# A change to a kernel

A Trainium2 kernel in raw Bass. Each change is traced through the code before it is run; then its result is given, and at the end why.

## The inputs

From the reference program:

~~~python
kernel_name = 'mk_gnn_preln_d2_gnn_r8_20d13c'
~~~

The reference program's inputs, by name, type and shape:

~~~text
x: float32 [1250, 512]
src: int32 [20000]
dst: int32 [20000]
L0_gnn_norm1_g: float32 [512]
L0_gnn_norm1_b: float32 [512]
L0_gnn_norm2_g: float32 [512]
L0_gnn_norm2_b: float32 [512]
L0_gnn_W_conv: float32 [512, 512]
L0_gnn_b_conv: float32 [512]
L0_gnn_Wq: float32 [512, 512]
L0_gnn_Wk: float32 [512, 512]
L0_gnn_Wv: float32 [512, 512]
L0_gnn_Wo: float32 [512, 512]
L0_gnn_proj: float32 [256, 64]
L1_gnn_eps: float32 []
L1_gnn_W1: float32 [512, 1024]
L1_gnn_b1: float32 [1024]
L1_gnn_g1: float32 [1024]
L1_gnn_be1: float32 [1024]
L1_gnn_W2: float32 [1024, 512]
L1_gnn_b2: float32 [512]
L1_gnn_g2: float32 [512]
L1_gnn_be2: float32 [512]
~~~

## The kernel

This version passes the check below. Parts that the changes do not touch are left out, as marked.

~~~python
from contextlib import ExitStack
import concourse.bass as bass
from concourse import mybir
F32 = mybir.dt.float32
F32R = mybir.dt.float32r
F16 = mybir.dt.float16
F8 = mybir.dt.float8e4
I32 = mybir.dt.int32
U8 = mybir.dt.uint8
ALU = mybir.AluOpType
ACT = mybir.ActivationFunctionType
AX = mybir.AxisListType
P = 128
KIB = 1024
N, D, HID, E = 1250, 512, 1024, 20000
HEADS, DH, M, MAXN = 8, 64, 256, 256
LN_EPS = BN_EPS = 1e-5
KEPS = 1e-6
T = 10
L = N // T
FB = D // P
# ... lines 22 to 25 left out
Q = 4
W = 50
NW = N // W
# ... lines 29 to 39 left out
NPAR = sum(n for _, n in PARAMS)
PAR0 = {}
# ... lines 42 to 53 stand in the diff
        if c + 1 < NC:
            out += [("A", f, c + 1) for f in range(FB)]
        out += [("C", f, c) for f in range(FB)]
    return out
# ... lines 58 to 63 stand in the diff
        place[name] = (bank, used[bank])
# ... lines 65 to 72 stand in the diff
        take(f"B{f}{c}", n)
    for i in range(T):
# ... lines 75 to 91 left out
PLACE = plan_banks()
W1_AT = (3, 7)
OUT_TILES = [(0, 4), (4, 8), (8, 10)]
class Own:
    def __init__(self, eng, sem):
        self.eng, self.sem, self.n = eng, sem, 0
    def mark(self, ins):
        self.n += 1
        ins.then_inc(self.sem, 1)
        return self.n
    def after(self, n):
        self.eng.wait_ge(self.sem, n)
    def step(self, ins):
        self.after(self.mark(ins))
def gnn_kernel(nc, x, src, dst, params, eps, w_conv, wq, wk, wv, wo, proj, w1, w2, out):
    with ExitStack() as ctx:
        sems = {}
        def sem(name):
            if name not in sems:
                sems[name] = ctx.enter_context(nc.semaphore(name))
            return sems[name]
        def place(name, shape, dt, kib):
            pad = nc.sbuf_tensor(name + "_at", [P, int(kib * KIB)], U8)
            pad.__enter__()
            it = nc.sbuf_tensor(name, shape, dt)
            t = it.__enter__()
            it.__exit__(None, None, None)
            pad.__exit__(None, None, None)
            return t
# ... lines 121 to 124 left out
        ident = place("ident", [P, P], F32, 4.5)
# ... lines 126 to 147 left out
        bn_t = place("bn_t", [P, HB], F32, 87.125)
# ... lines 149 to 155 stand in the diff
        nbq = place("nbq", [P, HEADS, 2], F32, 87.5625)
        qmax = place("qmax", [P, HEADS, 2], F32, 87.625)
        zden = place("zden", [P, 2, 4], F32, 87.6875)
        diag = place("diag", [P, 2, HEADS, 2], F32, 87.75)
# ... lines 160 to 162 left out
        hh = place("hh", [L, T, D], F16, 45)
        hl = place("hl", [L, T, D], F16, 55)
        hT = place("hT", [P, FB, N], F32, 65)
        S = place("S", [CH, P, NCH + G], F16, 88)
        ring = place("ring", [CH, G, CODES], F16, 130)
        tqk = place("tqk", [P, 2, FB, MAXN], F32, 138)
        sq = place("sq", [P, 2, FB, MAXN], F32, 146)
        wA = place("wA", [P, FB, D], F32, 154)
        wB = place("wB", [P, FB, D], F32, 162)
        vaug = place("vaug", [P, 2, HEADS, DH + 1], F32, 170)
        attn = place("attn", [P, 2, D], F32, 174.25)
        attnT = place("attnT", [P, FB, MAXN], F32, 178.25)
        HR = 7
        hring = place("hring", [L, HR, D], F32, 182.25)
        x_in = place("x_in", [L, 8, D], F32, 138)
        x_in2 = place("x_in2", [L, 2, D], F32, 174.25)
        def x_tile(i):
            return x_in[:, i, :] if i < 8 else x_in2[:, i - 8, :]
        edge = place("edge", [P, 2, 2, CH], I32, 196.25)
        quo = place("quo", [P, 2, 2, CH], I32, 198.25)
        code_r = place("code_r", [P, 3, 2, CH], F32, 200.25)
        kf = place("kf", [P, 4, 2, M], F32, 182.25)
        qf = place("qf", [P, 2, 2, M], F32, 190.25)
        qfT = place("qfT", [P, 2, 2, MAXN], F32, 194.25)
        kv = place("kv", [P, HEADS, 2, DH + 1], F32, 198.25)
        projT = place("projT", [P, M], F32, 203.25)
# ... lines 189 to 199 left out
        wc_hi = place("wc_hi", [P, FB, D], F32R, 182.25)
        wc_lo = place("wc_lo", [P, FB, D], F32R, 190.25)
# ... lines 202 to 216 left out
        full = [sem(f"full{i}") for i in range(8)]
        free = [sem(f"free{i}") for i in range(8)]
        def open_group(eng, name):
            bank, turn = PLACE[name]
            if turn:
                eng.wait_ge(free[bank], turn)
            return banks[bank]
        def close_group(ins, name):
            ins.then_inc(full[PLACE[name][0]], 1)
        def read_group(eng, name):
            bank, turn = PLACE[name]
            eng.wait_ge(full[bank], turn + 1)
# ... lines 229 to 234 stand in the diff
        out_t = out.rearrange("(t l) d -> l t d", l=L)
# ... lines 236 to 241 stand in the diff
        def _(sp):
            for a, d in enumerate((dst_t, src_t)):
                sp.dma_start(edge[:, a, 0, :], d[0:P, :]).then_inc(sem("d_edge"), 16)
# ... lines 245 to 261 stand in the diff
                sp.dma_start(x1[:, 5 * half:5 * half + 5, :],
                             x_t[5 * half:5 * half + 5].rearrange("t l d -> l t d")).then_inc(sem(f"d_x1{half}"), 16)
            sp.wait_ge(full[PLACE["C32"][0]], PLACE["C32"][1] + 1)
            sp.dma_start(w1_s[:], w_t(w1)[:, 0:2, :]).then_inc(sem("d_w1"), 16)
            sp.wait_ge(sem("s_w1"), 1)
            sp.dma_start(w1_s[:], w_t(w1)[:, 2:4, :]).then_inc(sem("d_w1"), 16)
            sp.wait_ge(sem("s_w1"), 2)
            for f in range(FB):
                if f == 1:
                    sp.wait_ge(sem("s_x1h"), T)
                    sp.wait_ge(sem("s_hlb"), T)
                    sp.wait_ge(full[PLACE["g9"][0]], PLACE["g9"][1] + 1)
                if f == 2:
                    sp.wait_ge(full[PLACE["Z72"][0]], PLACE["Z72"][1] + 1)
                sp.dma_start(w2_s[f][:], w_t(w2)[:, :, f * P:(f + 1) * P]).then_inc(sem(f"d_w2{f}"), 16)
            for f in range(FB - 1):
                sp.wait_ge(sem("s_out"), 3 * (f + 1))
                sp.dma_start(out_t[:, :, f * P:(f + 1) * P], x1[:, :, f * P:(f + 1) * P])\
                  .then_inc(sem("d_out"), 16)
            for j, (t0, t1) in enumerate(OUT_TILES):
                sp.wait_ge(sem("s_out"), 3 * (FB - 1) + j + 1)
                sp.dma_start(out_t[:, t0:t1, (FB - 1) * P:], x1[:, t0:t1, (FB - 1) * P:]).then_inc(sem("d_out"), 16)
            sp.wait_ge(sem("d_out"), 16 * (FB - 1 + len(OUT_TILES)))
        @block.gpsimd
        def _(pool):
# ... lines 287 to 309 left out
            pool.memset(half2[0:DH, 0:1], 0.5).then_inc(c, 1)
            pool.wait_ge(c, NCONST - 1)
            pool.memset(half2[DH:P, 1:2], 0.5).then_inc(c, 1)
            pool.wait_ge(c, NCONST)
            pool.memset(vaug[:, :, :, DH:], 1.0).then_inc(sem("s_vones"), 1)
# ... lines 315 to 317 left out
            def row_scales(i, n, done):
# ... lines 319 to 321 left out
                pool.tensor_scalar(b, ln_tmp[:, 1, i:i + n], -1.0, None, ALU.mult).then_inc(done, 1)
            def batch_scales(k, n, g, b, done):
# ... lines 324 to 327 left out
                pool.tensor_tensor(t, b, bn_tmp[:, 0, k:k + n], ALU.subtract).then_inc(done, 1)
            def low_rows(i):
                pool.wait_ge(sem("s_hh"), i + 1)
                pool.tensor_tensor(hl[:, i, :], hring[:, i % HR, :], hh[:, i, :], ALU.subtract)\
                    .then_inc(sem("s_hl"), 1)
# ... lines 333 to 369 stand in the diff
                    c0, w = COLS[ci]
# ... lines 371 to 377 left out
            def add_rows(i):
                pool.wait_ge(sem("s_hb"), i + 1)
                pool.wait_ge(sem("s_hhb"), i + 1)
                pool.tensor_tensor(x1[:, i, :], x1[:, i, :], hring1[:, i % 3, :], ALU.add).then_inc(sem("s_x1h"), 1)
# ... lines 382 to 408 left out
            for f in range(FB):
                pool.wait_ge(sem("s_mvu"), f + 1)
# ... lines 411 to 416 stand in the diff
            for a in range(2):
                act.dma_start(proj_d[:, :, a * DH:(a + 1) * DH], proj.rearrange("(a p) d -> p a d", p=P))\
                   .then_inc(sem("d_par"), 16)
            act.dma_start(eps_col[:], eps.broadcast_to([P, 1])).then_inc(sem("d_par"), 16)
            def copy(o, i, scale=1.0):
                return act.activation(o, i, ACT.Copy, scale=scale)
            def rows_T(i):
# ... lines 424 to 429 stand in the diff
                if i >= HR:
                    act.wait_ge(sem("s_hl"), i - HR + 1)
# ... lines 432 to 439 stand in the diff
                    rows_T(int(name[2]))
                elif name == "PT":
# ... lines 442 to 444 left out
                elif name[0] == "V":
                    nt = int(name[1])
# ... lines 447 to 449 left out
                elif name in ("Q0", "Q1", "K0", "K1"):
                    a, f = "QK".index(name[0]), 2 * int(name[1])
# ... lines 452 to 507 stand in the diff
                    c0, w = COLS[ci]
                    act.wait_ge(sem("s_agf"), n + 1)
                    copy(agg_hi[:, f, c0:c0 + w], aggf[:, n % 4, 0:w]).then_inc(sem("s_agh"), 1)
# ... lines 511 to 521 left out
            for i in range(T):
                act.wait_ge(sem("s_rsb"), i + 1)
                if i >= 3:
                    act.wait_ge(sem("s_x1h"), i - 2)
                    act.wait_ge(sem("s_hlb"), i - 2)
                    act.wait_ge(full[7], PLACE[f"g{i - 3}"][1] + 1)
                act.activation(hring1[:, i % 3, :], x1[:, i, :], ACT.Relu,
                               bias=ln_b[:, i:i + 1], scale=ln_s[:, i:i + 1]).then_inc(sem("s_hb"), 1)
                act.activation(hh[:, i, :], x1[:, i, :], ACT.Relu,
                               bias=ln_b[:, i:i + 1], scale=ln_s[:, i:i + 1]).then_inc(sem("s_hhb"), 1)
# ... lines 532 to 581 left out
            def u_norm(f):
# ... lines 583 to 585 left out
                for t0, t1 in OUT_TILES:
                    act.activation(orr[:, f % 2, t0 * L:t1 * L], ur[:, f % 2, t0 * L:t1 * L], ACT.Relu,
                                   bias=bn_t[:, f:f + 1], scale=bn_s[:, f:f + 1]).then_inc(sem("s_o"), 1)
# ... lines 589 to 599 left out
        def _(dve):
# ... lines 601 to 612 left out
            def row_stats(i):
                dve.wait_ge(sem(f"d_x{i // 2}"), 16)
                own.step(dve.bn_stats(st_row[:, i % 2, :], x_tile(i)))
# ... lines 616 to 623 stand in the diff
            n_slo = dve.tensor_copy(slo[:, 0:NCH], ps[0:CH, NCH:2 * NCH])
            free_group(n_slo, "codes")
# ... lines 626 to 630 left out
            dve.wait_ge(free[PLACE["ranges"][0]], PLACE["ranges"][1] + 1)
# ... lines 632 to 638 left out
            dve.sem_inc(sem("s_ranges"), 1)
            dve.tensor_tensor(rng_f[:, 3:4], rng_f[:, 2:3], rng_f[:, 1:2], ALU.subtract).then_inc(sem("s_span"), 1)
# ... lines 641 to 643 left out
            dve.wait_ge(free[PLACE["codes"][0]], PLACE["codes"][1] + 1)
# ... lines 645 to 648 left out
                free_group(dve.tensor_reduce(most[:], ps[0:1, 0:NW], AX.X, ALU.max), "SPAN")
            def attention(name):
                if name == "SPAN":
                    span()
                elif name == "DG":
                    ps = read_group(dve, name)
# ... lines 655 to 674 stand in the diff
                    z = zden[:, :, :].rearrange("p a (h n) -> p a h n", h=2)
                    own.step(dve.tensor_scalar(z[:, 0], ps[:, :, :, DH], KEPS, None, ALU.add))
                    own.step(dve.reciprocal(z[:, 1], z[:, 0]))
                    for h in range(2):
                        o = attn[:, :, (2 * g + h) * DH:(2 * g + h + 1) * DH]
                        zz = zden[:, 1, 2 * h:2 * h + 2].unsqueeze(2).broadcast_to([P, 2, DH])
                        ins = dve.tensor_tensor(o, ps[:, h, :, 0:DH], zz, ALU.mult)
                    free_group(ins, name)
# ... lines 683 to 689 stand in the diff
                    n_deg[0] = own.mark(dve.reciprocal(rdb[:, c0:c0 + w], rdb[:, c0:c0 + w]))
                    dve.sem_inc(free[PLACE[name][0]], 1)
                elif name[:2] == "WO":
# ... lines 693 to 703 left out
                    dve.sem_inc(free[PLACE[name][0]], 1)
# ... lines 705 to 716 left out
            def low_counts(t):
                if t == 1:
                    dve.wait_ge(sem("s_atlo0"), 1)
                with dve.If_lt(big_r, span_r):
                    if t < 1:
                        dve.wait_ge(sem("s_atlo0"), 1)
                    dve.wait_ge(sem("s_at"), t + 1)
                    dve.tensor_tensor(ATlo[:, :, t * W:(t + 1) * W],
                                      banks[t % 2][0:L, 0:CODES].rearrange("p (a b) -> p a b", a=T),
                                      AT[:, :, t * W:(t + 1) * W], ALU.subtract, saturate=False)\
                       .then_inc(sem("s_lo"), 1)
                with dve.Else():
                    dve.sem_inc(sem("s_lo"), 1)
            for t in range(NW):
                dve.load([lo_r, hi_r], ranges[t:t + 1, :])
                lo, hi = dve.snap(lo_r, min_val=0, max_val=NCH - 1), dve.snap(hi_r, min_val=1, max_val=NCH)
                dve.reg_add(need_r, hi_r, G - 1)
# ... lines 734 to 741 left out
                with dve.Fori(lo, hi, G) as i:
                    for j in range(G):
                        if j % Q == 0:
                            dve.reg_add(taken, taken, Q)
                            dve.wait_ge(sem("s_slot"), dve.snap(taken, min_val=Q, max_val=1 << 20))
                        ins = dve.tensor_scalar(ring[:, j, :], iota_code[0:CH], code[:, bass.ds(i + j, 1)],
                                                float(-CODES * t), ALU.subtract, ALU.is_equal)
                        if j % Q == Q - 1:
                            ins.then_inc(sem("s_hot"), 1)
# ... lines 751 to 757 stand in the diff
                    if not 0 <= n < FB * NC:
                        continue
                    f, ci = divmod(n, NC)
                    if n == 0:
                        for i in range(T):
                            dve.wait_ge(free[PLACE[f"hT{i}"][0]], PLACE[f"hT{i}"][1] + 1)
                    c0, w = COLS[ci]
                    own.mark(feature_stats(f, ci, hT[:, f, c0:c0 + w]))
                if t == STATS_AT + FB * NC // 2:
                    own.after(own.n)
                    for f in range(FB):
# ... lines 769 to 780 stand in the diff
            n = 0
            def finish_agg():
                f, ci, k, mark = pend.pop(0)
# ... lines 784 to 787 left out
                dve.scalar_tensor_tensor(aggf[:, k % 4, 0:w], indb[:, c0:c0 + w], bn_t[:, f:f + 1],
                                         tmpr[:, k % 2, 0:w], ALU.mult, ALU.add).then_inc(sem("s_agf"), 1)
            for kind, f, ci in CONV:
                c0, w = COLS[ci]
                name = f"{kind}{f}{ci}"
                if kind == "A":
# ... lines 794 to 796 left out
                    mark = own.mark(dve.scalar_tensor_tensor(tmpr[:, n % 2, 0:w], ps[:, 0:w], bn_s[:, f:f + 1],
# ... lines 798 to 801 left out
                    dve.sem_inc(free[PLACE[name][0]], 1)
# ... lines 803 to 858 left out
            def z_stats(b, ci):
                c0, w = COLS[ci]
                bank, turn = PLACE[f"Z{b}{ci}"]
# ... lines 862 to 897 left out
            for f in range(FB):
                for ci in range(NC):
                    c0, w = COLS[ci]
                    bank, turn = PLACE[f"U{f}{ci}"]
# ... lines 902 to 912 left out
        def _(pe):
            def mm(o, l, r, start, stop):
                return pe.matmul(o, l, r, start=start, stop=stop, skip_group_check=True)
# ... lines 916 to 930 left out
            def turn_rows(i, rows, slots, h_done, name):
# ... lines 932 to 935 left out
                close_group(ins, name)
            hT_ready = [False]
            def released(name):
                bank, turn = PLACE[name]
                pe.wait_ge(free[bank], turn + 1)
            def attention(name):
                if name == "SPAN":
                    pe.wait_ge(sem("s_span"), 1)
                    close_group(mm(open_group(pe, name)[0:1, 0:NW], rng_f[:, 3:4], ident[0:NW, 0:NW], True, True), name)
# ... lines 945 to 952 left out
                if name == "PT":
                    pe.wait_ge(sem("d_par"), 64)
                    ps = open_group(pe, name)
                    for a in range(2):
                        pe.transpose(ps[:, a * P:(a + 1) * P], proj_d[:, a, :], ident[:])
# ... lines 958 to 969 stand in the diff
                        f = 2 * int(name[1]) + j
# ... lines 971 to 973 left out
                elif name[0] == "D" and name != "DG":
                    c0, w = COLS[int(name[1])]
                    windows = -(-(c0 + w) // W)
                    pe.wait_ge(sem("s_at"), windows)
                    pe.wait_ge(sem("s_lo"), windows)
                    if name == "D0":
                        released("SPAN")
                        pe.load([most_r], most[0:1, 0:1])
                    ps = open_group(pe, name)
                    ins = accumulate([(ps[:, 0:w], [(ones16[0:L, :], AT[:, k, c0:c0 + w]) for k in range(T)],
                                       [(ones16[0:L, :], ATlo[:, k, c0:c0 + w]) for k in range(T)])])[0]
                elif name == "DG":
# ... lines 986 to 988 left out
                    for a in range(2):
                        for f in range(FB):
                            for n in range(2):
# ... lines 992 to 1006 stand in the diff
                        h = 2 * g + j
                        for m in range(2):
                            for n in range(2):
# ... lines 1010 to 1026 stand in the diff
                        for n in range(2):
                            for m in range(2):
                                ins = mm(ps[:, j, n, :], qfT[:, h % 2, m, n * P:(n + 1) * P], kv[:, h, m, :],
                                         m == 0, m == 1)
                elif name[:2] == "AT":
                    nt = int(name[2])
                    released("O3")
                    ps = open_group(pe, name)
# ... lines 1035 to 1048 stand in the diff
                for ps, pairs, _ in groups:
                    mm(ps, *pairs[0], True, False)
# ... lines 1051 to 1067 left out
            pe.sem_inc(sem("s_slot"), G)
            rest_r = pe.alloc_register("further_chunks_pe")
            def count_body(ps, i, opens):
                for j in range(G):
# ... lines 1072 to 1074 left out
                    ins = mm(ps[:, 0:CODES], S[:, :, bass.ds(i + j, 1)].rearrange("e l c -> e (l c)"),
                             ring[:, j, :], opens and j == 0, False)
# ... lines 1077 to 1082 stand in the diff
                    pe.wait_ge(sem("s_at"), t - 1)
                    pe.wait_ge(sem("s_lo"), t - 1)
                ps = banks[t % 2]
                count_body(ps, lo, True)
                pe.reg_add(rest_r, lo_r, G)
                with pe.If_lt(rest_r, hi_r):
                    with pe.Fori(pe.snap(rest_r, min_val=G, max_val=NCH), hi, G) as i:
# ... lines 1090 to 1100 stand in the diff
            def split3(ps, w, wts, acts, ks):
                (w_hi, w_lo), (x_hi, x_lo) = wts, acts
                n = 0
                for k in ks:
# ... lines 1105 to 1118 left out
            for kind, f, ci in CONV:
# ... lines 1120 to 1124 left out
                else:
                    pe.wait_ge(sem("s_wc"), 1)
# ... lines 1127 to 1216 left out
def kernel(**inputs):
# ... lines 1218 to 1221 left out
    def get(name):
        return _np.ascontiguousarray(inputs[name])
    p0, p1 = "L0_gnn_", "L1_gnn_"
# ... lines 1225 to 1240 left out
~~~

## The check

Each version is built for the chip and then run in the instruction-level simulator with its race detector on. The run must end, and the outputs must be finite and agree with the reference within bounds. A version can fail by a data race, a semaphore race, a deadlock, NaN or inf, wrong values, a read of memory that it has not written, or a refusal by the build. The simulator fills memory that was never written with NaN and refuses most reads of bytes that still belong to an earlier tile. The race detector takes semaphore waits and drains, with what follows from them, as order. Queue order serves between TensorE's matmuls and transposes, except in the row-tile case below; on another engine it does not order a compute instruction's write after an earlier compute instruction's read, whatever the distance. It also counts as data races, when nothing orders them, two engines on one PSUM bank and 32-partition quadrant, reads included; two matmuls from different row tiles of one tiling mode into one bank and quadrant; and two Pool instructions in which different Q7 cores both read or both write the same 16 partitions, the cores being counted from each operand's start partition. A wait on an engine's compute instruction covers its earlier compute instructions. Most reads of SBUF or PSUM bytes last written under another tensor's name are refused, padding included.

## Change 1, to the kernel above

~~~diff
--- before.py
+++ after.py
@@ -42,12 +42,11 @@
 for _n, _k in PARAMS:
     PAR0[_n] = sum(k for _, k in PARAMS[:len(PAR0)])
 SLOTS = [s.split() for s in (
-    "hT0 hT1 SPAN", "hT2 hT3 PT", "hT4 hT5 V0", "hT6 hT7 V1", "hT8 hT9 K0", "K1", "Q0", "Q1 UK0", "UK1 DG", "UK2 UK3",
-    "UQ0 UQ1", "KV0 KV1", "QT0 QT1", "UK4 UK5", "UK6 UK7 UQ2", "O0 UQ3", "KV2 KV3 QT2", "QT3 UQ4", "O1 UQ5",
-    "QT4 UQ6", "QT5 UQ7", "O2", "QT6 QT7 D0", "O3 D1", "AT0 AT1", "D2", "WO0 WO1", "")]
-STATS_AT = 4
-ATT = [name for slot in SLOTS for name in slot]
-assert len(SLOTS) >= NW
+    "hT0 hT1 hT2 K0 K1", "PT Q0", "Q1 hT3", "SPAN UK0 hT4 hT5", "DG hT6 hT7", "hT8 hT9 V0 MX0", "UQ0", "V1 QT0",
+    "KV0 UK1", "UQ1", "MX1 O0", "QT1", "KV1 UK2", "UQ2", "MX2 O1", "QT2", "KV2 UK3", "UQ3", "MX3 O2",
+    "QT3", "KV3 D0", "O3", "D1", "AT0 AT1", "WO0 WO1", "D2")]
+STATS_AT = 10
+assert len(SLOTS) == NW + 1
 def conv_order():
     out = [("A", f, 0) for f in range(FB)]
     for c in range(NC):
@@ -58,6 +57,8 @@
 CONV = conv_order()
 A1_FIRST = [(f, c) for f in (0, 1) for c in range(NC)]
 A1_REST = [(f, c) for c in range(NC) for f in (2, 3)]
+PAIR_BANKS = {f"UK{g}": (2, 3) for g in range(4)} | {f"{u}{g}": (4, 5) for g in range(4) for u in ("UQ", "QT")}
+LONE_BANKS = {"K0": 2, "K1": 3, "Q0": 4, "Q1": 5, "WO0": 2, "WO1": 3, "AT0": 4, "AT1": 5, "D0": 2, "D1": 3, "D2": 2}
 def plan_banks():
     place, used = {}, [0] * 8
     def take(name, bank):
@@ -65,8 +66,15 @@
         used[bank] += 1
     take("codes", 2)
     take("ranges", 3)
-    for n, name in enumerate(ATT):
-        take(name, 2 + n % 6)
+    single = 0
+    for slot in SLOTS:
+        for name in slot:
+            if name in PAIR_BANKS:
+                for bank in PAIR_BANKS[name]:
+                    take(f"{name}.{bank % 2}", bank)
+            else:
+                take(name, LONE_BANKS.get(name, 6 + single % 2))
+                single += name not in LONE_BANKS
     for n, (kind, f, c) in enumerate(CONV):
         take(f"{kind}{f}{c}", n % 8)
     for n, (f, c) in enumerate(A1_FIRST):
@@ -149,7 +157,6 @@
         ln_tmp = place("ln_tmp", [L, 2, T], F32, 87.15625)
         ln_s = place("ln_s", [L, T], F32, 87.25)
         ln_b = place("ln_b", [L, T], F32, 87.3125)
-        kmax = place("kmax", [P, HEADS, 2], F32, 87.375)
         kmax1 = place("kmax1", [P, HEADS], F32, 87.4375)
         kmaxall = place("kmaxall", [P, HEADS], F32, 87.46875)
         nbk = place("nbk", [P, HEADS, 2], F32, 87.5)
@@ -229,6 +236,9 @@
             return banks[bank]
         def free_group(ins, name):
             ins.then_inc(free[PLACE[name][0]], 1)
+        def heads_of(name):
+            g = int(name[2])
+            return 2 * g, 2 * g + 1
         def pcol(name, k=0, n=1):
             return par[:, PAR0[name] + k:PAR0[name] + k + n]
         x_t = x.rearrange("(t l) d -> t l d", l=L)
@@ -236,6 +246,10 @@
         dst_t, src_t = (a.rearrange("(c e) -> c e", e=CH) for a in (dst, src))
         def w_t(w):
             return w.rearrange("(k p) n -> p k n", p=P)
+        def load_x(eng, pair):
+            i = 2 * pair
+            eng.dma_start(x_in[:, i:i + 2, :] if i < 8 else x_in2[:], x_t[i:i + 2].rearrange("t l d -> l t d"))\
+               .then_inc(sem(f"d_x{pair}"), 16)
         NCONST = 14
         block = ctx.enter_context(nc.Block())
         @block.sync
@@ -245,17 +259,17 @@
             sp.wait_ge(sem("s_epad"), 1)
             for a, d in enumerate((dst_t, src_t)):
                 sp.dma_start(edge[0:NCH - P, a, 1, :], d[P:NCH, :]).then_inc(sem("d_edge"), 16)
-            for i in range(0, T, 2):
-                sp.dma_start(x_in[:, i:i + 2, :] if i < 8 else x_in2[:], x_t[i:i + 2].rearrange("t l d -> l t d"))\
-                  .then_inc(sem(f"d_x{i // 2}"), 16)
-            sp.dma_start(wA[:], w_t(wv)).then_inc(sem("d_wA"), 16)
             sp.dma_start(wB[:], w_t(wk)).then_inc(sem("d_wB"), 16)
+            load_x(sp, 2)
+            sp.dma_start(wA[:], w_t(wq)).then_inc(sem("d_wA"), 16)
+            load_x(sp, 3)
+            load_x(sp, 4)
+            sp.wait_ge(full[PLACE["K1"][0]], PLACE["K1"][1] + 1)
+            sp.dma_start(wB[:], w_t(wv)).then_inc(sem("d_wB"), 16)
+            sp.wait_ge(full[PLACE["Q1"][0]], PLACE["Q1"][1] + 1)
+            sp.dma_start(wA[:], w_t(wo)).then_inc(sem("d_wA"), 16)
             sp.wait_ge(full[PLACE["V1"][0]], PLACE["V1"][1] + 1)
-            sp.dma_start(wA[:], w_t(wq)).then_inc(sem("d_wA"), 16)
-            sp.wait_ge(full[PLACE["K1"][0]], PLACE["K1"][1] + 1)
-            sp.dma_start(wB[:], w_t(wo)).then_inc(sem("d_wB"), 16)
-            sp.wait_ge(full[PLACE["Q1"][0]], PLACE["Q1"][1] + 1)
-            sp.dma_start(wA[:], w_t(w_conv)).then_inc(sem("d_wA"), 16)
+            sp.dma_start(wB[:], w_t(w_conv)).then_inc(sem("d_wB"), 16)
             sp.wait_ge(full[PLACE["WO1"][0]], PLACE["WO1"][1] + 1)
             sp.wait_ge(sem("s_wc"), 1)
             for half in range(2):
@@ -333,37 +347,29 @@
             for pair in range(T // 2):
                 pool.wait_ge(sem("s_mv"), pair + 1)
                 row_scales(2 * pair, 2, sem("s_rs"))
-                if pair == 0:
+                if pair == 1:
                     pool.memset(ATlo_all[:].bitcast(I32), 0).then_inc(sem("s_atlo0"), 1)
                 if pair:
                     low_rows(2 * pair - 2)
                     low_rows(2 * pair - 1)
             low_rows(T - 2)
             low_rows(T - 1)
-            for slot in range(len(SLOTS) + 1):
-                for name in (SLOTS[slot - 1] if slot else []):
-                    if name in ("UK3", "UK7"):
-                        h0 = 0 if name == "UK3" else 4
-                        pool.wait_ge(sem("s_kmax"), 1 + h0 // 4)
-                        own.step(pool.partition_all_reduce(kmaxall[:, h0:h0 + 4], kmax1[:, h0:h0 + 4], P,
-                                                           bass.bass_isa.ReduceOp.max))
-                        b = nbk[:, h0:h0 + 4, :]
-                        own.step(pool.tensor_tensor(b, diag[:, 1, h0:h0 + 4, :],
-                                                    kmaxall[:, h0:h0 + 4].unsqueeze(2).broadcast_to([P, 4, 2]), ALU.add))
-                        pool.tensor_scalar(b, b, -1.0, None, ALU.mult).then_inc(sem("s_nbk"), 1)
-                        for h in range(h0, h0 + 4):
-                            pool.wait_ge(free[PLACE[f"UK{h}"][0]], PLACE[f"UK{h}"][1] + 1)
+            for slot in SLOTS:
+                for name in slot:
+                    if name[:2] == "MX":
+                        for h in heads_of(name):
+                            pool.wait_ge(sem("s_ek"), h + 1)
                             pool.tensor_scalar(kf[:, h % 4], kf[:, h % 4], 1.0 / 16, KEPS, ALU.mult, ALU.add)\
                                 .then_inc(sem("s_kf"), 1)
                     if name[:2] == "UQ":
-                        h = int(name[2])
-                        pool.wait_ge(free[PLACE[name][0]], PLACE[name][1] + 1)
-                        pool.tensor_scalar(qf[:, h % 2], qf[:, h % 2], 1.0 / 16, KEPS, ALU.mult, ALU.add)\
-                            .then_inc(sem("s_qf"), 1)
+                        for h in heads_of(name):
+                            pool.wait_ge(sem("s_eq"), h + 1)
+                            pool.tensor_scalar(qf[:, h % 2], qf[:, h % 2], 1.0 / 16, KEPS, ALU.mult, ALU.add)\
+                                .then_inc(sem("s_qf"), 1)
             pool.wait_ge(sem("s_mv1"), 1)
             batch_scales(0, FB, pcol("n1g", 0, FB), pcol("n1b", 0, FB), sem("s_bn1"))
             pool.wait_ge(sem("s_wch"), 1)
-            pool.tensor_tensor(wc_lo[:], wA[:], wc_hi[:].bitcast(F32), ALU.subtract).then_inc(sem("s_wc"), 1)
+            pool.tensor_tensor(wc_lo[:], wB[:], wc_hi[:].bitcast(F32), ALU.subtract).then_inc(sem("s_wc"), 1)
             n = 0
             for kind, f, ci in CONV:
                 if kind == "A":
@@ -411,6 +417,8 @@
                 batch_scales(f, 1, pcol("g2", f), pcol("be2", f), sem("s_bnu"))
         @block.scalar
         def _(act):
+            load_x(act, 0)
+            load_x(act, 1)
             act.wait_ge(sem("s_const"), NCONST)
             act.activation(tables[:], half2[:, 0:1], ACT.Copy)
             act.dma_start(par_r[:], params).then_inc(sem("d_par"), 16)
@@ -424,6 +432,9 @@
                 ps = read_group(act, f"hT{i}")
                 free_group(copy(hT[:, :, i * L:(i + 1) * L],
                                 ps[:, 0:FB * L].rearrange("p (f l) -> p f l", f=FB)), f"hT{i}")
+            def rows_high(i):
+                act.activation(hh[:, i, :], x_tile(i), ACT.Relu,
+                               bias=ln_b[:, i:i + 1], scale=ln_s[:, i:i + 1]).then_inc(sem("s_hh"), 1)
             def rows(i):
                 act.wait_ge(sem(f"d_x{i // 2}"), 16)
                 act.wait_ge(sem("s_rs"), i // 2 + 1)
@@ -432,8 +443,6 @@
                     act.wait_ge(full[PLACE[f"hT{i - HR}"][0]], PLACE[f"hT{i - HR}"][1] + 1)
                 act.activation(hring[:, i % HR, :], x_tile(i), ACT.Relu,
                                bias=ln_b[:, i:i + 1], scale=ln_s[:, i:i + 1]).then_inc(sem("s_h"), 1)
-                act.activation(hh[:, i, :], x_tile(i), ACT.Relu,
-                               bias=ln_b[:, i:i + 1], scale=ln_s[:, i:i + 1]).then_inc(sem("s_hh"), 1)
             SCALE = float(DH) ** -0.25
             def attention(name):
                 if name[:2] == "hT":
@@ -452,56 +461,70 @@
                     ps = read_group(act, name)[:].rearrange("p (f n) -> p f n", f=2)
                     copy(tqk[:, a, f:f + 2, :], ps, SCALE).then_inc(sem("s_tqk"), 1)
                     free_group(act.activation(sq[:, a, f:f + 2, :], ps, ACT.Square, scale=SCALE), name)
-                elif name in ("UK3", "UK7"):
-                    h0 = 0 if name == "UK3" else 4
-                    act.wait_ge(sem("s_nbk"), 1 + h0 // 4)
-                    if h0:
-                        act.wait_ge(full[PLACE["KV1"][0]], PLACE["KV1"][1] + 1)
-                    else:
+                elif name[:2] == "MX":
+                    g = int(name[2])
+                    act.wait_ge(sem("s_nbk"), g + 1)
+                    if g == 0:
                         act.wait_ge(sem("s_hl"), T)
-                    for h in range(h0, h0 + 4):
-                        ps = read_group(act, f"UK{h}")
+                        act.wait_ge(full[PLACE["hT9"][0]], PLACE["hT9"][1] + 1)
+                    if g >= 2:
+                        act.wait_ge(full[PLACE[f"KV{g - 2}"][0]], PLACE[f"KV{g - 2}"][1] + 1)
+                    for j, h in enumerate(heads_of(name)):
+                        ps = read_group(act, f"UK{g}.{j}")
                         act.activation(kf[:, h % 4, 0, :], ps[:, 0:M], ACT.Exp, bias=nbk[:, h, 0:1])
-                        free_group(act.activation(kf[:, h % 4, 1, :], ps[:, M:], ACT.Exp, bias=nbk[:, h, 1:2]),
-                                   f"UK{h}")
+                        act.activation(kf[:, h % 4, 1, :], ps[:, M:], ACT.Exp, bias=nbk[:, h, 1:2])\
+                           .then_inc(sem("s_ek"), 1)
+                        act.wait_ge(sem("s_ek"), h + 1)
+                        act.sem_inc(free[PLACE[f"UK{g}.{j}"][0]], 1)
                 elif name[:2] == "UQ":
-                    h = int(name[2])
-                    act.wait_ge(sem("s_nbq"), h + 1)
-                    if h >= 2:
-                        act.wait_ge(full[PLACE[f"QT{h - 2}"][0]], PLACE[f"QT{h - 2}"][1] + 1)
-                    ps = read_group(act, name)
-                    act.activation(qf[:, h % 2, 0, :], ps[:, 0:M], ACT.Exp, bias=nbq[:, h, 0:1])
-                    free_group(act.activation(qf[:, h % 2, 1, :], ps[:, M:], ACT.Exp, bias=nbq[:, h, 1:2]), name)
+                    g = int(name[2])
+                    if g:
+                        act.wait_ge(full[PLACE[f"QT{g - 1}.1"][0]], PLACE[f"QT{g - 1}.1"][1] + 1)
+                    for j, h in enumerate(heads_of(name)):
+                        act.wait_ge(sem("s_nbq"), h + 1)
+                        ps = read_group(act, f"UQ{g}.{j}")
+                        act.activation(qf[:, h % 2, 0, :], ps[:, 0:M], ACT.Exp, bias=nbq[:, h, 0:1])
+                        act.activation(qf[:, h % 2, 1, :], ps[:, M:], ACT.Exp, bias=nbq[:, h, 1:2])\
+                           .then_inc(sem("s_eq"), 1)
+                        act.wait_ge(sem("s_eq"), h + 1)
+                        act.sem_inc(free[PLACE[f"UQ{g}.{j}"][0]], 1)
                 elif name[:2] == "KV":
                     g = int(name[2])
                     ps = read_group(act, name)
                     free_group(copy(kv[:, 2 * g:2 * g + 2], ps[:, 0:4 * (DH + 1)]
                                     .rearrange("p (h m d) -> p h m d", h=2, m=2)), name)
                 elif name[:2] == "QT":
-                    h = int(name[2])
-                    if h >= 2:
-                        o = f"O{(h - 2) // 2}"
-                        act.wait_ge(full[PLACE[o][0]], PLACE[o][1] + 1)
-                    ps = read_group(act, name)
-                    free_group(copy(qfT[:, h % 2], ps[:].rearrange("p (m n) -> p m n", m=2)), name)
+                    g = int(name[2])
+                    if g:
+                        act.wait_ge(full[PLACE[f"O{g - 1}"][0]], PLACE[f"O{g - 1}"][1] + 1)
+                    for j in range(2):
+                        ps = read_group(act, f"{name}.{j}")
+                        free_group(copy(qfT[:, j], ps[:].rearrange("p (m n) -> p m n", m=2)), f"{name}.{j}")
                 elif name[:2] == "AT":
                     nt = int(name[2])
                     ps = read_group(act, name)
                     free_group(copy(attnT[:, :, nt * P:(nt + 1) * P],
                                     ps[:].rearrange("p (f n) -> p f n", f=FB)), name)
+            def rows_of(slot):
+                return [int(name[2]) for name in slot if name[:2] == "hT"]
+            for i in rows_of(SLOTS[0]):
+                rows(i)
             for t in range(len(SLOTS)):
+                for i in rows_of(SLOTS[t + 1]) if t < NW else ():
+                    rows(i)
+                    rows_high(i)
                 for name in SLOTS[t]:
-                    if name[:2] == "hT":
-                        rows(int(name[2]))
-                for name in (SLOTS[t - 1] if t else []):
                     attention(name)
+                    if t == 0 and name == "hT2":
+                        for i in rows_of(SLOTS[0]):
+                            rows_high(i)
                 if t < NW:
                     act.wait_ge(sem("s_win"), t + 1)
                     copy(AT[:, :, t * W:(t + 1) * W],
                          banks[t % 2][0:L, 0:CODES].rearrange("p (a b) -> p a b", a=T)).then_inc(sem("s_at"), 1)
-            act.wait_ge(sem("d_wA"), 48)
+            act.wait_ge(sem("d_wB"), 48)
             act.wait_ge(full[PLACE["O3"][0]], PLACE["O3"][1] + 1)
-            copy(wc_hi[:], wA[:]).then_inc(sem("s_wch"), 1)
+            copy(wc_hi[:], wB[:]).then_inc(sem("s_wch"), 1)
             n = 0
             for kind, f, ci in CONV:
                 if kind == "A":
@@ -616,8 +639,8 @@
                 ins = dve.bn_aggr(mv_row[:, i, :], st_row[:, i % 2, :])
                 if i % 2:
                     ins.then_inc(sem("s_mv"), 1)
-            row_stats(0)
-            row_stats(1)
+            for i in range(4):
+                row_stats(i)
             dve.wait_ge(sem("s_const"), NCONST)
             ps = read_group(dve, "codes")
             own.mark(dve.tensor_copy(code[:, 0:NCH], ps[0:CH, 0:NCH]))
@@ -655,20 +678,26 @@
                     free_group(dve.tensor_copy(diag[:], ps[:, 0:32].rearrange("p (a h n) -> p a h n", a=2, h=HEADS)), name)
                     dve.wait_ge(free[PLACE["DG"][0]], PLACE["DG"][1] + 1)
                 elif name[:2] == "UK":
-                    h = int(name[2])
+                    for j, h in enumerate(heads_of(name)):
+                        ps = read_group(dve, f"{name}.{j}")
+                        own.mark(dve.tensor_reduce(kmax1[:, h:h + 1], ps[:], AX.X, ALU.max))
+                    own.after(own.n)
+                    dve.sem_inc(sem("s_kmax"), 1)
+                elif name[:2] == "MX":
+                    g = int(name[2])
                     ps = read_group(dve, name)
-                    own.mark(dve.tensor_reduce(kmax[:, h, :], ps[:].rearrange("p (n m) -> p n m", n=2), AX.X, ALU.max))
-                    if h % 4 == 3:
-                        own.after(own.n)
-                        own.step(dve.tensor_tensor(kmax1[:, h - 3:h + 1], kmax[:, h - 3:h + 1, 0],
-                                                   kmax[:, h - 3:h + 1, 1], ALU.max))
-                        dve.sem_inc(sem("s_kmax"), 1)
+                    own.step(dve.tensor_reduce(kmaxall[:, 2 * g:2 * g + 2],
+                                               ps[:, 0:2 * P].rearrange("p (h k) -> p h k", h=2), AX.X, ALU.max))
+                    dve.sem_inc(free[PLACE[name][0]], 1)
+                    dve.scalar_tensor_tensor(nbk[:, 2 * g:2 * g + 2, :], diag[:, 1, 2 * g:2 * g + 2, :], -1.0,
+                                             kmaxall[:, 2 * g:2 * g + 2].unsqueeze(2).broadcast_to([P, 2, 2]),
+                                             ALU.mult, ALU.subtract).then_inc(sem("s_nbk"), 1)
                 elif name[:2] == "UQ":
-                    h = int(name[2])
-                    ps = read_group(dve, name)
-                    own.step(dve.tensor_reduce(qmax[:, h, :], ps[:].rearrange("p (n m) -> p n m", n=2), AX.X, ALU.max))
-                    dve.scalar_tensor_tensor(nbq[:, h, :], diag[:, 0, h, :], -1.0, qmax[:, h, :],
-                                             ALU.mult, ALU.subtract).then_inc(sem("s_nbq"), 1)
+                    for j, h in enumerate(heads_of(name)):
+                        ps = read_group(dve, f"{name}.{j}")
+                        own.step(dve.tensor_reduce(qmax[:, h, :], ps[:].rearrange("p (n m) -> p n m", n=2), AX.X, ALU.max))
+                        dve.scalar_tensor_tensor(nbq[:, h, :], diag[:, 0, h, :], -1.0, qmax[:, h, :],
+                                                 ALU.mult, ALU.subtract).then_inc(sem("s_nbq"), 1)
                 elif name[0] == "O":
                     g = int(name[1])
                     ps = read_group(dve, name)[:, 0:4 * (DH + 1)].rearrange("p (h n d) -> p h n d", h=2, n=2)
@@ -683,7 +712,7 @@
                 elif name[0] == "D":
                     c0, w = COLS[int(name[1])]
                     if name == "D0":
-                        dve.wait_ge(full[PLACE["UQ7"][0]], PLACE["UQ7"][1] + 1)
+                        dve.wait_ge(full[PLACE["UQ3.1"][0]], PLACE["UQ3.1"][1] + 1)
                     ps = read_group(dve, name)
                     own.mark(dve.tensor_scalar(indb[:, c0:c0 + w], ps[:, 0:w], 1.0, None, ALU.min))
                     own.step(dve.tensor_scalar(rdb[:, c0:c0 + w], ps[:, 0:w], 1.0, None, ALU.max))
@@ -751,7 +780,7 @@
                 if t:
                     low_counts(t - 1)
                 dve.reg_sub(span_r, hi_r, lo_r)
-                for i in (2 + 2 * t, 3 + 2 * t):
+                for i in (4 + 2 * t, 5 + 2 * t):
                     if i < T:
                         row_stats(i)
                 for n in (2 * (t - STATS_AT), 2 * (t - STATS_AT) + 1):
@@ -769,12 +798,11 @@
                         own.mark(dve.bn_aggr(mv_f[:, f, :], st_f[:, f].rearrange("p c s -> p (c s)")))
                     own.after(own.n)
                     dve.sem_inc(sem("s_mv1"), 1)
-                for name in (SLOTS[t - 1] if t else []):
+                for name in SLOTS[t]:
                     attention(name)
             low_counts(NW - 1)
-            for slot in SLOTS[NW - 1:]:
-                for name in slot:
-                    attention(name)
+            for name in SLOTS[NW]:
+                attention(name)
             dve.wait_ge(sem("s_bn1"), 1)
             own.after(n_deg[0])
             pend = []
@@ -958,12 +986,12 @@
                     ins = pe.transpose(ps[:, M:M + NPAR], par_r[:], ident[0:NPAR, 0:NPAR])
                 elif name[0] == "V":
                     nt = int(name[1])
-                    pe.wait_ge(sem("d_wA"), 16)
+                    pe.wait_ge(sem("d_wB"), 32)
                     ps = open_group(pe, name)
                     for k in range(FB):
-                        ins = mm(ps[:], hT[:, k, nt * P:(nt + 1) * P], wA[:, k, :], k == 0, k == FB - 1)
+                        ins = mm(ps[:], hT[:, k, nt * P:(nt + 1) * P], wB[:, k, :], k == 0, k == FB - 1)
                 elif name in ("Q0", "Q1", "K0", "K1"):
-                    w, d, n = (wA, "d_wA", 32) if name[0] == "Q" else (wB, "d_wB", 16)
+                    w, d, n = (wA, "d_wA", 16) if name[0] == "Q" else (wB, "d_wB", 16)
                     pe.wait_ge(sem(d), n)
                     ps = open_group(pe, name)
                     for j in range(2):
@@ -992,15 +1020,27 @@
                                 c = 16 * a + 4 * f + n
                                 ins = mm(ps[:, c:c + 3:2], sq[:, a, f, n * P:(n + 1) * P], half2[:], True, True)
                 elif name[:2] in ("UQ", "UK"):
-                    a, h = "QK".index(name[1]), int(name[2])
-                    released(f"{name[1]}{h // 4}")
+                    a, g = "QK".index(name[1]), int(name[2])
+                    released(f"{name[1]}{g // 2}")
+                    pair = [open_group(pe, f"{name}.{j}") for j in range(2)]
+                    for n in range(2):
+                        for j in range(2):
+                            rows = slice(j * DH, (j + 1) * DH)
+                            ins = mm(pair[j][:, n * M:(n + 1) * M], tqk[rows, a, g, n * P:(n + 1) * P],
+                                     projT[rows, :], True, True)
+                            if n == 1:
+                                close_group(ins, f"{name}.{j}")
+                    return
+                elif name[:2] == "MX":
+                    g = int(name[2])
+                    pe.wait_ge(sem("s_kmax"), g + 1)
                     ps = open_group(pe, name)
-                    p0 = DH * (h % 2)
-                    for n in range(2):
-                        ins = mm(ps[:, n * M:(n + 1) * M], tqk[p0:p0 + DH, a, h // 2, n * P:(n + 1) * P],
-                                 projT[p0:p0 + DH, :], True, True)
+                    for j, h in enumerate(heads_of(name)):
+                        ins = mm(ps[:, j * P:(j + 1) * P], kmax1[:, h:h + 1].broadcast_to([P, P]), ident[:], True, True)
                 elif name[:2] == "KV":
                     g = int(name[2])
+                    released("V0")
+                    released("V1")
                     pe.wait_ge(sem("s_kf"), 2 * g + 2)
                     ps = open_group(pe, name)[:, 0:4 * (DH + 1)].rearrange("p (h m d) -> p h m d", h=2, m=2)
                     for j in range(2):
@@ -1010,17 +1050,19 @@
                                 ins = mm(ps[:, j, m, :], kf[:, h % 4, n, m * P:(m + 1) * P], vaug[:, n, h, :],
                                          n == 0, n == 1)
                 elif name[:2] == "QT":
-                    h = int(name[2])
-                    pe.wait_ge(sem("s_qf"), h + 1)
-                    ps = open_group(pe, name)[:].rearrange("p (m n) -> p m n", m=2)
-                    for m in range(2):
-                        for n in range(2):
-                            ins = pe.transpose(ps[:, m, n * P:(n + 1) * P], qf[:, h % 2, n, m * P:(m + 1) * P], ident[:])
+                    pe.wait_ge(sem("s_qf"), 2 * int(name[2]) + 2)
+                    for j in range(2):
+                        ps = open_group(pe, f"{name}.{j}")[:].rearrange("p (m n) -> p m n", m=2)
+                        for m in range(2):
+                            for n in range(2):
+                                ins = pe.transpose(ps[:, m, n * P:(n + 1) * P], qf[:, j, n, m * P:(m + 1) * P], ident[:])
+                        close_group(ins, f"{name}.{j}")
+                    return
                 elif name[0] == "O":
                     g = int(name[1])
                     released(f"KV{g}")
-                    released(f"QT{2 * g}")
-                    released(f"QT{2 * g + 1}")
+                    released(f"QT{g}.0")
+                    released(f"QT{g}.1")
                     ps = open_group(pe, name)[:, 0:4 * (DH + 1)].rearrange("p (h n d) -> p h n d", h=2, n=2)
                     for j in range(2):
                         h = 2 * g + j
@@ -1035,14 +1077,14 @@
                     for f in range(FB):
                         ins = pe.transpose(ps[:, f * P:(f + 1) * P], attn[:, nt, f * P:(f + 1) * P], ident[:])
                 elif name[:2] == "WO":
-                    pe.wait_ge(sem("d_wB"), 32)
+                    pe.wait_ge(sem("d_wA"), 32)
                     released("AT0")
                     released("AT1")
                     ps = open_group(pe, name)
                     for j in range(2):
                         f = 2 * int(name[2]) + j
                         for k in range(FB):
-                            ins = mm(ps[:, j * MAXN:(j + 1) * MAXN], wB[:, k, f * P:(f + 1) * P], attnT[:, k, :],
+                            ins = mm(ps[:, j * MAXN:(j + 1) * MAXN], wA[:, k, f * P:(f + 1) * P], attnT[:, k, :],
                                      k == 0, k == FB - 1)
                 close_group(ins, name)
             def accumulate(groups):
@@ -1077,6 +1119,8 @@
                     if j % Q == Q - 1:
                         ins.then_inc(sem("s_slot"), Q)
             for t in range(NW):
+                for name in SLOTS[t]:
+                    attention(name)
                 pe.load([lo_r, hi_r], ranges[t:t + 1, :])
                 lo, hi = pe.snap(lo_r, min_val=0, max_val=NCH - 1), pe.snap(hi_r, min_val=1, max_val=NCH)
                 if t >= 2:
@@ -1090,11 +1134,8 @@
                         count_body(ps, i, False)
                 pe.end_ifs()
                 mm(ps[:, 0:1], ones16[0:CH, :], zeros16[0:CH, 0:1], False, True).then_inc(sem("s_win"), 1)
-                for name in SLOTS[t]:
-                    attention(name)
-            for slot in SLOTS[NW:]:
-                for name in slot:
-                    attention(name)
+            for name in SLOTS[NW]:
+                attention(name)
             pe.wait_ge(sem("s_at"), NW)
             pe.wait_ge(sem("s_lo"), NW)
             pe.wait_ge(sem("s_hl"), T)
~~~

### Trace

1. Hunks in order.
 - SLOTS is rewritten (26 slots), STATS_AT becomes 10, and the assert becomes `len(SLOTS) == NW + 1`.
 - PAIR_BANKS and LONE_BANKS are added. `plan_banks` now places pairs on banks 2/3 and 4/5, listed singles on banks 2 to 5, and the rest on 6/7.
 - `kmax` is dropped; `heads_of` and `load_x` are added.
 - SP order: wB=wk, x pair 2, wA=wq, x pairs 3 and 4, then wv to wB, wo to wA, w_conv to wB. ACT loads x pairs 0 and 1.
 - Pool: the ATlo memset moves to pair 1, the all-reduce goes, kf and qf scaling follows s_ek and s_eq, and wc_lo reads wB.
 - ACT: `rows_high` is split from `rows`; MX, UQ and QT work in pairs; the loop is shifted.
 - DVE: four row_stats come first, UK max and MX are new, and `SLOTS[t]` replaces `SLOTS[t-1]`.
 - PE: V reads wB, Q/WO read wA, UK/UQ use two row tiles, MX is a new matmul, and attention precedes the window.

2. Slot count. The three lines hold 8, 11 and 7 slots, 26 in all. NW = 1250/50 = 25, so the assert holds. Stats run two per window from t=10, which gives 12 by t=15 (COLS covers 1250 columns in 3 pieces), and `t == STATS_AT + 6` is 16. Nothing trips there.

3. Weight counts. wB is loaded as wk (16), wv (32) and w_conv (48); wA as wq (16) and wo (32). K waits d_wB 16, V waits 32, the wc_hi copy waits 48, Q waits d_wA 16 and WO waits 32. Each reload waits on the full mark of the last reader (K1, Q1, V1). These agree.

4. Could the row pipeline deadlock? DVE makes stats 0 to 3 first, so s_mv reaches 2. ACT runs `rows(0)`, `rows(1)`, `rows(2)`, needing s_rs 1 and 2. Pool pair 1 does row_scales before `low_rows(0)`, which waits s_hh 1, raised after hT2 in slot 0. At t=2 ACT needs s_rs 3: stats 4 and 5 come from DVE t=0, and Pool reaches pair 2 once s_hh is 2. At t=3 `rows(7)` needs s_hl 1, and at t=4 `rows(9)` needs s_hl 3. All come from earlier trips, so no cycle appears.

5. Do PE slot 0's K0 and K1 have their operands? They need 256 token columns. hT0 to hT2 give 375, so moving K ahead of hT3 is sound for the data. The operand lines of K are left out, but the column width is MAXN=256.

6. Row-tiled UK/UQ: head j uses tqk partitions 0-63 or 64-127 and writes `pair[j]`, on bank 2 or 3 (4 or 5 for UQ). Different row tiles therefore go to different banks. Reuse of a pair bank across names goes through `open_group`'s wait on `free`. No collision is seen here.

7. Moving K to slot 0 changes when its outputs are written. Which bytes are they? `tqk` is at 138 KiB with shape [P, 2, 4, 256] F32: 4 KiB per a, so a=1 occupies 142-146. `sq` is at 146, with a=1 at 150-154. `x_in` is also at 138: [L, 8, 512] F32 at 2 KiB per tile, so tile i occupies 138+2i to 140+2i. The diff changes none of these three placements.

8. By hand, for K0 (a=1, f=0): `copy(tqk[:, a, f:f + 2, :], ps, SCALE)` writes 142-144, which is x tile 2. The Square into `sq[:, 1, 0:2]` writes 150-152, which is x tile 6. K1 writes 144-146 (tile 3) and 152-154 (tile 7). Q0 in slot 1 writes tiles 0 and 4; Q1 writes 1 and 5. In the old order every `rows(i)` had run on ACT by t=4, and K0 was evacuated at t=5. Now K0 and K1 are evacuated at t=0.

9. What is unordered at K0? First, tile 6: `load_x(sp, 3)` writes x_in[6:8] and signals only d_x3. Before K0 ACT has waited d_x0 and d_x1 through `rows(0..2)`. Its K0 wait is full[K0], which on PE follows d_wB 16 and the hT copies. d_x3 is waited by DVE `row_stats(6)` at t=1 and by ACT `rows(6)` at t=3, both later than K0's Square on ACT's queue or not awaited by it. SP issues load_x(3) after wB with no wait between, and the Trainium skill's DMA page says DMAs from one queue do not complete in order, only the completion semaphore orders them. So the DMA's write and the Square's write to 150-152 KiB have no order.

10. Tile 2: `rows_high(2)` reads x_tile(2) on ACT just before K0's copy writes over it. PE's K0 can depend on the hT2 evacuation, but that precedes rows_high in ACT's queue. ACT does not wait s_hh before the copy. Queue order on ACT does not order a write after an earlier read, so this is a second unordered pair.

11. Is the harm also in values and ownership? `rows(3)` on ACT at t=1 reads tile 3 at 144-146, last written as tqk by K1. Likewise `row_stats(6)` at DVE t=1 reads tile 6 after either writer. No line reloads x_in. A refused read (bytes last written under another name) would therefore follow even if the races were ordered: tile 3 was loaded by pair 1 before `rows(2)`, and K1 overwrites it before `rows(3)` on the same queue.

12. Remaining places. The MX matmul takes `kmax1[:, h:h + 1].broadcast_to([P, P])` against ident: output [128,128] with each row equal to kmax1, reduced along the free axis, which is the global max. nbk = -diag - max, as before. kf, over hring, waits s_hl T and hT9's full mark. The D0 wait moves to UQ3.1. attn's overlap with x_in2 (tiles 8 and 9) closes in the order: O0 comes at slot 10, after rows(9) at t=4.

13. Weighing. The first damaging access is K0's evacuation in slot 0. Its copy is unordered with the ACT read of tile 2, and its Square is unordered with SP's load of tile 6. The refused read of tile 3 at ACT t=1 comes after both and is the chief rival. The forecast is a data race, met first, with a stale-tile read close behind.

Verdict before the run: it fails with a data race (chance of passing: 4 in 100).

### Result

The version failed with a data race.

~~~text
RaceCondition: Single-core race (core 0)
WRITE(tqk) without proper synchronization with prior op READ(x_in) which is Activation instruction #16, but this WRITE is only synchronized with Activation instructions through #13.
Prior Instruction I-557 : ACT Activation out=[dt.float16@hh_set+1024:[[5120, 125], [1, 512]]] in=[dt.float32@x_in_set+1024:[[4096, 125], [1, 512]], dt.float32@ln_b_set+2:[[10, 125], [1, 1]], dt.float32@ln_s_set+2:[[10, 125], [1, 1]], 0] func=ActivationFunctionType.Relu  update:S[s_hh]++1
Current Instruction I-559 : ACT Activation wait:S[full2]>=2 out=[dt.float32@tqk_set+1024:[[2048, 128], [1, 512]]] in=[dt.float32@bank2_set:[[512, 128], [1, 512]], 0, 0.3535533905932738, 0] func=ActivationFunctionType.Copy  update:S[s_tqk]++1
~~~

## Trying a fix

Step 10 found it: K0's `copy` into `tqk` (142-144 KiB) follows the tile 2 read #16, while the wait on full2 covers ACT only through #13. This repair places K and Q after tiles 0 to 7 and waits on `s_hh`, because steps 9 and 11 name later victims.

~~~diff
--- before.py
+++ after.py
@@ -43,5 +43,5 @@
     PAR0[_n] = sum(k for _, k in PARAMS[:len(PAR0)])
 SLOTS = [s.split() for s in (
-    "hT0 hT1 hT2 K0 K1", "PT Q0", "Q1 hT3", "SPAN UK0 hT4 hT5", "DG hT6 hT7", "hT8 hT9 V0 MX0", "UQ0", "V1 QT0",
+    "hT0 hT1 hT2", "PT", "hT3 SPAN", "hT4 hT5 K0 K1", "hT6 hT7 Q0 Q1 UK0 DG", "hT8 hT9 V0 MX0", "UQ0", "V1 QT0",
     "KV0 UK1", "UQ1", "MX1 O0", "QT1", "KV1 UK2", "UQ2", "MX2 O1", "QT2", "KV2 UK3", "UQ3", "MX3 O2",
     "QT3", "KV3 D0", "O3", "D1", "AT0 AT1", "WO0 WO1", "D2")]
@@ -460,4 +460,5 @@
                     a, f = "QK".index(name[0]), 2 * int(name[1])
                     ps = read_group(act, name)[:].rearrange("p (f n) -> p f n", f=2)
+                    act.wait_ge(sem("s_hh"), 8)
                     copy(tqk[:, a, f:f + 2, :], ps, SCALE).then_inc(sem("s_tqk"), 1)
                     free_group(act.activation(sq[:, a, f:f + 2, :], ps, ACT.Square, scale=SCALE), name)
~~~

ACT runs rows 6 and 7 at t=3 before K0 there, so `s_hh` reaches 8 and the wait covers all reads of `x_in`; `s_rs` and `d_x3` cover DVE and the loads. The slot count stays 26. SPAN and DG move so that hT5 and hT7 do not wait for DVE's work of the same slot. Left-out waits of DG, and first runs of MX and the row-tiled pairs, remain the risk; passing is more likely than not. Chance of passing: 66 in 100.

The patched version passed the check.

The pass confirms that the named race is gone and that none shows behind it. It proves neither the `s_hh` wait alone nor the moves of SPAN and DG, which no run tested apart; the patched version was not run on a chip. It cures the fault: tiles 0 to 7 are read before `tqk` or `sq` is written. It gives up K in slot 0 and Q in slots 1 and 2; K0 and K1 now stand in slot 3, where the kernel before the change had them in slots 4 and 5. The text before the run asked for more than each group needs: K0 lies over tiles 2 and 6, K1 over 3 and 7, Q0 over 0 and 4, and Q1 over 1 and 5, and only the loads and reads of its own tiles must come before a group's writes.

## Why change 1 failed

The deciding rule is the check's: queue order on ACT does not order a write after an earlier read, so the evacuation needs a wait that covers the last `rows_high` before it. In the kernel before the change K0 followed the hT8 and hT9 transposes, whose row waits (lines left out) likely ordered the reads.

On a chip (not run) the named pair alone is uncertain, ScalarE's queue being strict FIFO per the PSUM page. The overlay harms regardless: K1 overwrites tile 3 at 144 to 146 KiB before `rows(3)` reads it at t=1.

The trace in hindsight. The forecast of a data race was right. Step 10 decided it by naming the exact pair, and step 7's addresses hold. Slots recount to 8, 11 and 7, making 26.

Step 11 goes too far where it puts `row_stats(6)` after either writer of tile 6: its wait on `d_x3` orders it after the load, but no printed line orders it against K0's Square, which makes one more unordered pair. Step 2's three column pieces and step 5's operand widths rest partly on left-out lines. The tile 6 load race (step 9) and the stale tile 3 read (step 11) follow from the printed code, but the failing run did not reach them. The patched version has neither: K0 and K1 are evacuated at t=3, after `rows(6)` and `rows(7)` have waited for `d_x3` and all of tiles 0 to 7 has been read. The overlay itself remains.

To carry over. When a reordering moves a write earlier, recompute the byte ranges of every tensor placed over it, and find the wait or drain that orders each earlier load and read of those bytes before it. Under this check that includes, for a compute instruction's write, the reads of compute instructions just ahead on the same queue, on every engine but TensorE. Also check for reads that now fall after the write.
